# A change to a kernel

A Trainium2 kernel in raw Bass. Each change is traced through the code before it is run; then its result is given, and at the end why.

## The inputs

From the reference program:

~~~python
kernel_name = 'mk_recurrent_d1_jaxref_r4_ec16e7'
~~~

The reference program's inputs, by name, type and shape:

~~~text
L0_attn_x: float32 [8, 512, 512]
L0_attn_Wq: float32 [512, 512]
L0_attn_Wk: float32 [512, 128]
L0_attn_Wv: float32 [512, 128]
L0_attn_Wo: float32 [512, 512]
L0_attn_head_scales: float32 [8]
L0_ffn_gate_w: float32 [8, 512]
L0_ffn_W: float32 [512, 512]
L0_ffn_atoms: float32 [64, 4096]
L0_ffn_expert_atom_weights: float32 [8, 64]
L0_ffn_importance: float32 [8, 4096]
L0_ffn_mask_idx: int32 [4096]
~~~

## The kernel

This version passes the check below. Parts that the changes do not touch are left out, as marked.

~~~python
from contextlib import ExitStack
import concourse.bass as bass
from concourse import mybir
F32 = mybir.dt.float32
F32R = mybir.dt.float32r
BF16 = mybir.dt.bfloat16
I32 = mybir.dt.int32
U32 = mybir.dt.uint32
ALU = mybir.AluOpType
ACT = mybir.ActivationFunctionType
AX = mybir.AxisListType.X
P = 128
# ... lines 13 to 20 left out
E, A, NS = 8, 64, 4096
NSC = NS // P
TOPK = 2
NJ = TOPK * B * T // P + E
# ... lines 25 to 32 left out
NG = B * H
# ... lines 34 to 40 left out
def tile_at(g, r):
    for i in range(NI):
        n = batch_at(g, r + 2 * i)
        if n is not None:
# ... lines 45 to 48 left out
def _step_uses(g):
    uses = []
    for v, r in ((0, R_K0), (1, R_K1)):
        n = batch_at(g, r)
        if n is not None:
            uses += [("kh", n, v), ("kl", n, v)]
    n = batch_at(g, R_GEO)
    if n is not None:
        uses += [("tk", n), ("tq", n)]
    if route_at(g) is not None:
        uses += [("route", route_at(g))]
    t = tile_at(g, R_XT)
    if t is not None:
# ... lines 62 to 64 left out
    if t is not None:
        uses += [("pa", t)]
    t = tile_at(g, R_PB)
    if t is not None:
        uses += [("pb", t)]
    n = batch_at(g, R_MAX)
    if n is not None:
        uses += [("mm", n)]
    return uses
def route_at(g):
    return g // H if g >= 0 and g % H == 1 else None
# ... lines 76 to 83 left out
def build(nc, x, Wq, Wk, Wv, Wo, head_scales, gate_w, ffn_W, atoms, expert_atom_weights, importance,
# ... lines 85 to 89 left out
    upd_d = nc.dram_tensor("upd_d", (C * C + P, E), F32, kind="Internal").ap()
    x_f = x.rearrange("b t c -> (b t) c")
    out_f = out.rearrange("b t c -> (b t) c")
    with ExitStack() as ctx:
        def sem(name):
            return ctx.enter_context(nc.semaphore(name))
        def psum(name, shape, dt=F32):
            return ctx.enter_context(nc.psum_tensor(name, shape, dt))
        def keep(name, shape, dt=F32):
# ... lines 99 to 102 left out
        before = keep("before", [P, P], BF16)
# ... lines 104 to 121 left out
        UPD = keep("UPD", [P, NSC, E])
        DSTI = keep("DSTI", [P, NSC], I32)
        whole = ExitStack()
# ... lines 125 to 134 left out
        SIG = DP[:, 3 * NS:3 * NS + NSC * E]
# ... lines 136 to 159 left out
        idx_col = pb("idx_col", [P, NSC], I32)
        ibits = pb("ibits", [P, 2, NSC], I32)
        fcol = pb("fcol", [P, 4, NSC])
        idx_t = pb("idx_t", [NSC, 2, P], I32)
        UPR = pb("UPR", [P, NSC, 3, E], BF16)
# ... lines 165 to 190 left out
        TIX = rb("TIX", [P, 1], I32)
# ... lines 192 to 243 left out
        scv = [sb(f"scv{k}", [P, E]) for k in range(2)]
# ... lines 245 to 247 left out
        PL = cmpj[0:NJ].rearrange("j n e -> j (n e)")[:, 0:2 * P].rearrange("j (p e) -> j p e", e=2)
        TLI = keep("TLI", [P, NJ], I32)
        GL = keep("GL", [P, NJ])
        GI = [keep(f"GI{k}", [P, 1], I32) for k in range(4)]
        GG = [keep(f"GG{k}", [P, 1]) for k in range(2)]
        XG = [stage[k // 2][:].rearrange("p r e -> p (r e)")[:, k % 2 * C:(k % 2 + 1) * C] for k in range(4)]
        YG = [stage[2][:].rearrange("p r e -> p (r e)")[:, k * C:(k + 1) * C] for k in range(2)]
        XGTH = [keep(f"XGTH{k}", [P, NC, P], F32R) for k in range(2)]
        XGTL = [keep(f"XGTL{k}", [P, NC, P], F32R) for k in range(2)]
        experts = ExitStack()
        DPH = experts.enter_context(nc.sbuf_tensor("DPH", [P, NC * E * C], F32R))
        DPHv = DPH[:].rearrange("p (c e r) -> p c e r", c=NC, e=E)
        experts.close()
        WOR = AOL
        WOH = keep("WOH", [P, NC, C], F32R)
        WOL = keep("WOL", [P, NC, C], F32R)
        FI = [[keep(f"FI{k}{m}", [P, 1], I32) for m in range(TOPK)] for k in range(FS)]
        FY = [[keep(f"FY{k}{m}", [P, C]) for m in range(TOPK)] for k in range(FS)]
        FX = [keep(f"FX{k}", [P, C]) for k in range(FS)]
        FA = [keep(f"FA{k}", [P, C]) for k in range(FS)]
        FATH = [keep(f"FATH{k}", [P, NC, P], F32R) for k in range(2)]
        FATL = [keep(f"FATL{k}", [P, NC, P], F32R) for k in range(2)]
        FO = [keep(f"FO{k}", [P, C]) for k in range(FS)]
        early_in = sem("early_in")
        consts_in = sem("consts_in")
        late_in = sem("late_in")
        passed = sem("passed")
        weights_in = sem("weights_in")
        zero_made = sem("zero_made")
        zeroed = sem("zeroed")
        pre = {n: sem("pre_" + n) for n in ("pe", "act", "dve", "pool")}
        fills = sem("fills")
        x_in = [sem(f"x_in{k}") for k in range(2)]
        xn_out = [sem(f"xn_out{k}") for k in range(2)]
        ao_out = [sem(f"ao_out{k}") for k in range(2)]
        work_full = [sem(f"work_full{k}") for k in range(2)]
        work_free = [sem(f"work_free{k}") for k in range(2)]
        stats_made = sem("stats_made")
        bst_made = sem("bst_made")
        mv_made = sem("mv_made")
        rstd_made = sem("rstd_made")
        xn_made = sem("xn_made")
        xh_made = sem("xh_made")
        rope_parts = sem("rope_parts")
        top_made = sem("top_made")
        qk_made = sem("qk_made")
        khi_made = sem("khi_made")
        klo_made = sem("klo_made")
        qhi_made = sem("qhi_made")
        qlo_made = sem("qlo_made")
        geo_a = sem("geo_a")
        geo_cols = sem("geo_cols")
        kr_made = sem("kr_made")
        cum_made = sem("cum_made")
        qn_made = sem("qn_made")
        nmg_made = sem("nmg_made")
        kg_made = sem("kg_made")
        sc_full = sem("sc_full")
        gs_full = sem("gs_full")
        nm_made = sem("nm_made")
        l_made = sem("l_made")
        rl_made = sem("rl_made")
        rr_made = sem("rr_made")
        c_made = sem("c_made")
        ct_full = sem("ct_full")
        ct_made = sem("ct_made")
# ... lines 314 to 320 stand in the diff
        gate_in = sem("gate_in")
        gate_out = sem("gate_out")
        places = sem("places")
        prow_made = sem("prow_made")
        tix_made = sem("tix_made")
        posi_made = sem("posi_made")
        pl_rows = sem("pl_rows")
        pairs_out = sem("pairs_out")
        pairs_in = sem("pairs_in")
        lists_made = sem("lists_made")
        stage_in = [sem(f"stage_in{k}") for k in range(STAGES)]
        dp_made = sem("dp_made")
        gi_made = sem("gi_made")
        xg_in = [sem(f"xg_in{k}") for k in range(4)]
        xg_read = sem("xg_read")
        xgh_made = sem("xgh_made")
        xgt_made = sem("xgt_made")
        dph_made = sem("dph_made")
        dpl_made = sem("dpl_made")
        wo_in = sem("wo_in")
        wo_made = sem("wo_made")
        fah_made = sem("fah_made")
        gg_made = sem("gg_made")
        yg_made = sem("yg_made")
        y_full = sem("y_full")
        y_out = [sem(f"y_out{k}") for k in range(2)]
        fi_made = sem("fi_made")
        fy_in = [sem(f"fy_in{k}") for k in range(FS)]
        fx_in = [sem(f"fx_in{k}") for k in range(FS)]
        fa_in = [sem(f"fa_in{k}") for k in range(FS)]
        fa_read = sem("fa_read")
        fat_made = sem("fat_made")
        s_full = sem("s_full")
        z_made = sem("z_made")
        g_made = sem("g_made")
        sg_made = sem("sg_made")
        fo_made = sem("fo_made")
        out_out = [sem(f"out_out{k}") for k in range(FS)]
        block = ctx.enter_context(nc.Block())
        def work_wait(eng, sems, name):
            eng.wait_ge(sems[WHERE[name] % 2], WHERE[name] // 2 + 1)
        def work_emptied(eng, name):
            eng.wait_ge(work_free[WHERE[name] % 2], WHERE[name] // 2 + 2)
        def wsem(name, sems):
            return sems[WHERE[name] % 2]
        def wbank(name):
            return work[WHERE[name] % 2]
        EXPS = {"s3": 1, "s2": 2, "g3": 3, "s01": 5, "g2": 6, "g01": 8}
        DVE_SLOTS, DVE_SOFTMAX, DVE_WEIGHTS, DVE_VALUES, DVE_EARLIER, DVE_PLACES = 1, 5, 11, 23, 30, 37
        ACT_SUM, ACT_AWT, ACT_WEIGHTS, ACT_SIG = 1, 2, 4, 5
        PE_SLOTS, PE_AWT, PE_GATE, PE_IMP, PE_DELTA, PE_SUM, PE_COUNT = 1, 2, 3, 4, 5, 6, 7
        FILLS = 11
        DP_ORDER = [(c, r) for c in (3, 2, 0, 1) for r in range(NC)]
        LISTS = 3
        @block.sync
        def _(sp):
            for dst, src in ((ident[:], c_ident), (eaw[:], expert_atom_weights),
                             (idx_t[:, 0, :], mask_idx.rearrange("(n p) -> n p", p=P))):
                sp.dma_start(dst, src).then_inc(early_in, 16)
            sp.dma_start(X[0][:], x_f[0:P, :]).then_inc(x_in[0], 16)
            sp.dma_start(X[1][:], x_f[P:2 * P, :]).then_inc(x_in[1], 16)
            sp.dma_start(gw[:], gate_w).then_inc(weights_in, 16)
            for dst, src in ((WQ, Wq), (WKV[:, :, 0:KC], Wk), (WKV[:, :, KC:2 * KC], Wv)):
                sp.dma_start(dst, src.rearrange("(k p) n -> p k n", p=P)).then_inc(weights_in, 16)
            for dst, src in ((idx_row, mask_idx.rearrange("(a s) -> a s", a=1).broadcast_to((P, NS))),
                             (imp_sb, importance), (at_sb, atoms), (rope[:], c_rope.rearrange("p (a i d) -> p a i d", a=2, i=NI)),
                             (rows_f[:], c_rows), (hs[:, 1, :], head_scales.rearrange("(a h) -> a h", a=1).broadcast_to((P, H))),
                             (dirs[:], c_dirs.rearrange("p (a h d) -> p a h d", a=2, h=H)), (onehot[:], c_onehot)):
                sp.dma_start(dst, src).then_inc(consts_in, 16)
            sp.dma_start(WF[:], ffn_W.rearrange("(k p) c -> p k c", p=P)).then_inc(late_in, 16)
            def traffic(t):
                row = t * P
                sp.wait_ge(xn_made, t + 1)
                sp.dma_start(xn_d[row:row + P, :], XN[t % 2][:]).then_inc(xn_out[t % 2], 16)
                if t + 2 < NT:
                    sp.dma_start(X[t % 2][:], x_f[row + 2 * P:row + 3 * P, :]).then_inc(x_in[t % 2], 16)
            def heads_out(b, half):
                src = AOL[:] if b == B - 1 else AO
                cols = slice(half * (C // 2), (half + 1) * (C // 2))
                sp.wait_ge(ao_made, b * H + (half + 1) * REP)
                sp.dma_start(ao_d[b * T:b * T + T, cols].rearrange("(i p) c -> p i c", p=P), src[:, :, cols]) \
                    .then_inc(ao_out[half], 16)
            for i in range(NI):
                traffic(i)
                if i == 0:
                    sp.wait_ge(zero_made, 1)
                    sp.dma_start(pair_d.rearrange("(p n) e -> p (n e)", p=P), zsrc[:, 0:(E * CT + E) * 2]) \
                        .then_inc(zeroed, 16)
                for m in (2 * i, 2 * i + 1):
                    sp.dma_start(upd_d[m * 32768:(m + 1) * 32768, :].rearrange("(p n) e -> p (n e)", p=P),
                                 zsrc).then_inc(zeroed, 16)
            for g in range(FIRST, NG - H):
                if g > 0 and g % H == 0:
                    heads_out(g // H - 1, 1)
                t = tile_at(g, R_NORM)
                if t is not None:
                    traffic(t)
                if g % H == 4 and g > 0:
                    heads_out(g // H, 0)
            heads_out(B - 2, 1)
            for k in range(2):
# ... lines 422 to 428 stand in the diff
                    sp.wait_ge(dp_made, n - STAGES + 1)
                sp.dma_start(stage[n % STAGES][:], upd_d[c * P * C:(c + 1) * P * C, :]
                             .rearrange("(p r) e -> p r e", p=P)[:, r * P:(r + 1) * P, :]) \
                    .then_inc(stage_in[n % STAGES], 16)
            for half in range(2):
                heads_out(B - 1, half)
            for half in range(2):
                sp.wait_ge(ao_out[half], 16 * B)
            sp.dma_start(WOR[:], Wo.rearrange("(k p) n -> p k n", p=P)).then_inc(wo_in, 16)
            with sp.Fori(0, NJ // 2) as q:
                made = [sp.snap(q * 2 + (k + 3)) for k in range(2)]
                row = [sp.snap(q * (2 * P) + k * P) for k in range(2)]
                for k in range(2):
                    sp.wait_ge(yg_made, made[k])
                    sp.dma_start(y_d[bass.ds(row[k], P), :], YG[k]).then_inc(y_out[k], 16)
            sp.wait_ge(yg_made, NJ + 2)
            for k in range(FS):
                sp.dma_start(FA[k][:], ao_d[k * P:(k + 1) * P, :]).then_inc(fa_in[k], 16)
                sp.dma_start(FX[k][:], x_f[k * P:(k + 1) * P, :]).then_inc(fx_in[k], 16)
            with sp.Fori(1, NT // FS) as q:
                made = [sp.snap(q * FS + (k - FS + 1)) for k in range(FS)]
                row = [sp.snap(q * (FS * P) + k * P) for k in range(FS)]
                done = [sp.snap(q * (FS * P) + (k - FS) * P) for k in range(FS)]
                for k in range(FS):
                    sp.wait_ge(fa_read, made[k])
                    sp.dma_start(FA[k][:], ao_d[bass.ds(row[k], P), :]).then_inc(fa_in[k], 16)
                    sp.wait_ge(fo_made, made[k])
                    sp.dma_start(out_f[bass.ds(done[k], P), :], FO[k][:]).then_inc(out_out[k], 16)
                    sp.dma_start(FX[k][:], x_f[bass.ds(row[k], P), :]).then_inc(fx_in[k], 16)
            for k in range(FS):
                n = NT - FS + k
                sp.wait_ge(fo_made, n + 1)
                sp.dma_start(out_f[n * P:(n + 1) * P, :], FO[k][:]).then_inc(out_out[k], 16)
            for k in range(FS):
                sp.wait_ge(out_out[k], 16 * (NT // FS + 1))
        @block.gpsimd
        def _(pool):
            def low(n, i):
                q = QHL[n % 2]
                pool.wait_ge(khi_made, n * NI + (i + 1))
                pool.tensor_tensor(KLD[:, i, :, :, :],
                                   QK[:, i, QC:].rearrange("p (v d) -> p v d", v=KVH).unsqueeze(2)
                                   .broadcast_to((P, KVH, 2, DH)),
                                   KHD[:, i, :, :, :], op=ALU.subtract).then_inc(klo_made, 1)
                pool.wait_ge(qhi_made, n * NI + (i + 1))
                pool.tensor_tensor(q[:, i, :, 1, :], QK[:, i, 0:QC].rearrange("p (h d) -> p h d", h=H),
                                   q[:, i, :, 0, :], op=ALU.subtract).then_inc(qlo_made, 1)
            def inverse_deviation(t):
                pool.wait_ge(stats_made, t + 1)
# ... lines 478 to 491 stand in the diff
                    work_emptied(pool, ("tk", n))
                if g >= 2:
                    pool.wait_ge(gs_full, (g - 1) * 3)
                pool.tensor_scalar(KG[g % 2][0:24, :], KRX[n % 2][0:24, :], onehot[0:24, h:h + 1], None, ALU.mult) \
                    .then_inc(kg_made, 1)
            pool.memset(CTS[:], 0.0).then_inc(zero_made, 1)
            pool.memset(maskN[:], 0.0).then_inc(pre["pool"], 1)
            pool.memset(before[:], 1.0).then_inc(pre["pool"], 1)
            pool.wait_ge(pre["pool"], 2)
            pool.affine_select(out=maskN[:], in_=maskN[:], compare_op=ALU.is_ge, fill=NEG, base=0,
                               pattern=[[-1, P]], channel_multiplier=1).then_inc(fills, 1)
            pool.affine_select(out=before[:], in_=before[:], compare_op=ALU.is_gt, fill=0.0, base=0,
                               pattern=[[1, P]], channel_multiplier=-1).then_inc(fills, 1)
            for dst, value in ((ones_row[:], 1.0), (mhalf[:], -0.5), (TQ[:], 0.0), (TK[:], 0.0),
                               (QG[0][:].bitcast(F32), 0.0), (QG[1][:].bitcast(F32), 0.0),
                               (KG[0][:].bitcast(F32), 0.0), (KG[1][:].bitcast(F32), 0.0),
                               (CMX[:], 0.0)):
                pool.memset(dst, value).then_inc(fills, 1)
            pool.wait_ge(fills, FILLS)
            pool.sem_inc(z_made, FS)
            pool.sem_inc(xg_read, 4)
            for t in range(NI):
                inverse_deviation(t)
            for i in range(NI):
                low(0, i)
            one_head_rows(0)
            one_head_rows(1)
            inverse_deviation(NI)
            pool.wait_ge(zeroed, 16 * 9)
            pool.wait_ge(pre["dve"], DVE_PLACES)
            for c in range(NI):
                scatter(c)
            def scatter_pairs(b):
                pool.wait_ge(prow_made, b + 1)
                pool.sem_inc(passed, 1)
                for i in range(NI):
                    for m in range(TOPK):
                        pool.indirect_dma_start(
                            out=pair_d, out_offset=bass.IndirectOffsetOnAxis(ap=posb[:, b % 2, i, m:m + 1], axis=0),
                            in_=prow[:, b % 2, i, m, :], in_offset=None).then_inc(pairs_out, 16)
            for g in range(FIRST, NG):
                t = tile_at(g - 1, R_LEAD)
                if t is not None:
                    low(t // NI, t % NI)
                if 0 <= g < NG - 2:
                    one_head_rows(g + 2)
                t = tile_at(g, R_NORM)
                if t is not None and t + 1 < NT:
                    inverse_deviation(t + 1)
                if 0 <= g < NG - H and g % 2 == 0:
                    scatter(NI + g // 2)
                if g >= 0 and g % H == 3:
                    scatter_pairs(g // H)
            pool.wait_ge(tix_made, 1)
            pool.wait_ge(lists_made, 1)
            pool.wait_ge(pairs_out, 16 * TOPK * NT)
            pool.indirect_dma_start(
                out=PL.rearrange("j p e -> j (p e)"), out_offset=None, in_=pair_d.rearrange("(j p) e -> j (p e)", p=P),
                in_offset=bass.IndirectOffsetOnAxis(ap=TIX[0:NJ, 0:1], axis=0)).then_inc(pairs_in, 16)
            pool.wait_ge(dp_made, NC * NC)
            pool.wait_ge(l_made, NG * 8)
            pool.wait_ge(ao_made, B * H)
            pool.wait_ge(lists_made, LISTS)
            with pool.Fori(0, NJ // 4) as q:
                for k in range(4):
# ... lines 557 to 560 left out
                    pool.indirect_dma_start(
                        out=XG[k], out_offset=None, in_=xn_d,
                        in_offset=bass.IndirectOffsetOnAxis(ap=GI[k][:, 0:1], axis=0)).then_inc(xg_in[k], 16)
# ... lines 564 to 566 left out
            with pool.Fori(0, NT // FS) as q:
                for k in range(FS):
# ... lines 569 to 573 left out
                    for m in range(TOPK):
                        pool.indirect_dma_start(
                            out=FY[k][m][:], out_offset=None, in_=y_d,
                            in_offset=bass.IndirectOffsetOnAxis(ap=FI[k][m][:, 0:1], axis=0)).then_inc(fy_in[k], 16)
        @block.tensor
        def _(pe):
# ... lines 580 to 702 left out
            def step(g):
                ahead, now, behind = 0 <= g < NG - 1, g >= 0, g > 0
                if ahead:
                    scores(g + 1, "s3")
                if behind:
                    values(g - 1, 3)
                if ahead:
                    scores(g + 1, "s2")
                    rank_one(g + 1, "g3")
                if behind:
                    values(g - 1, 2)
                if ahead:
                    scores(g + 1, "s01")
                if now:
                    weight_rows(g, 0)
                if behind:
                    values(g - 1, 1)
                    values(g - 1, 0)
                if ahead:
                    rank_one(g + 1, "g2")
                if now:
                    weight_rows(g, 1)
                for v, r in ((0, R_K0), (1, R_K1)):
                    n = batch_at(g, r)
                    if n is not None:
                        k_rows(n, v)
                n = batch_at(g, R_GEO)
                if n is not None:
                    geo_rows(n)
                if route_at(g) is not None:
                    route_counts(route_at(g))
                t = tile_at(g, R_XT)
                if t is not None:
                    transpose_x(t)
                if ahead:
# ... lines 738 to 740 left out
                if now:
                    weight_rows(g, 2)
                if t is not None:
                    project_q(t)
                t = tile_at(g, R_PB)
                if t is not None:
                    project_rest(t)
                n = batch_at(g, R_MAX)
                if n is not None:
# ... lines 750 to 752 left out
            tr(SG[2][:, 0:NSC], idx_t[:, 1, :].bitcast(F32), NSC).then_inc(pre["pe"], 1)
# ... lines 754 to 767 left out
            for n in range(NSC):
                last = pe.transpose(SG[0][:, n * E:(n + 1) * E], imp_sb[:, n * P:(n + 1) * P], ident[A:A + E, A:A + E])
            last.then_inc(pre["pe"], 1)
            for n in range(NSC):
# ... lines 772 to 778 left out
            for n in range(NSC):
                m, o = n // (NSC // 2), n % (NSC // 2) * 3 * E
# ... lines 781 to 788 left out
            for n in range(NSC):
# ... lines 790 to 876 left out
            for k in range(FS):
                if k + 1 < FS:
                    out_rows(NT // FS - 1, k + 1)
                out_project(NT // FS - 1, k)
        @block.scalar
        def _(act):
            act.sem_inc(xgt_made, 2)
            def x_columns(t):
                name = ("xt", t)
                work_wait(act, work_full, name)
                act.activation(XTH[t % 2][:].rearrange("p c t -> p (c t)"), wbank(name)[:], ACT.Copy) \
                    .then_inc(xh_made, 1)
            def take_q(t):
                name = ("pa", t)
                if t >= 2:
                    act.wait_ge(qk_made, t - 1)
                work_wait(act, work_full, name)
                act.activation(QR[t % 2][:, 0:QC], wbank(name)[:, 0:QC], ACT.Copy).then_inc(wsem(name, work_free), 1)
            def take_rest(t):
                name, n, i = ("pb", t), t // NI, t % NI
                work_wait(act, work_full, name)
                src = wbank(name)
                act.activation(QR[t % 2][:, QC:QC + KC], src[:, 0:KC], ACT.Copy)
                act.activation(V[:, n % 3, i, :, :], src[:, KC:2 * KC].rearrange("p (v d) -> p v d", v=KVH), ACT.Copy)
                act.activation(LG[:, n % 2, i, :], src[:, 2 * KC:2 * KC + E], ACT.Copy) \
                    .then_inc(wsem(name, work_free), 1)
            def gate_exponential(n):
                act.wait_ge(gate_in, n + 1)
                act.activation(gd[:, 1, :], gd[:, 0, :], ACT.Exp).then_inc(gate_out, 1)
            def leading(n, i):
                act.wait_ge(qk_made, n * NI + (i + 1))
                act.activation(KHD[:, i, :, :, :].bitcast(F32R),
                               QK[:, i, QC:].rearrange("p (v d) -> p v d", v=KVH).unsqueeze(2)
                               .broadcast_to((P, KVH, 2, DH)), ACT.Copy).then_inc(khi_made, 1)
                act.activation(QHL[n % 2][:, i, :, 0, :].bitcast(F32R),
                               QK[:, i, 0:QC].rearrange("p (h d) -> p h d", h=H), ACT.Copy).then_inc(qhi_made, 1)
            def rows(name, dst, n):
                work_wait(act, work_full, name)
                return act.activation(dst, wbank(name)[0:n, :], ACT.Copy) \
                    .then_inc(wsem(name, work_free), 1)
            def geo_copies(n):
                rows(("tk", n), KRX[n % 2][:], 80)
                rows(("tq", n), QG[n % 2][0:24, :], 24)
            def k_copies(n, v):
                rows(("kh", n, v), K1[:, v, :], P)
                rows(("kl", n, v), K2[:, v, :], P)
            def exp_scores(g, i):
                act.wait_ge(nm_made, g * NI + {3: 1, 2: 2, 1: 4, 0: 4}[i])
                bank, at_ = {3: (0, 0), 2: (1, 0), 1: (0, 0), 0: (0, 2 * P)}[i]
                w = P * (i + 1)
                act.activation(PT[g % 2][:, OFF[i]:OFF[i] + w], SG[bank][:, at_:at_ + w], ACT.Exp,
                               bias=NM[:, g % 2, i:i + 1], accum_out=LS[:, g % 2, 0, i:i + 1]).then_inc(l_made, 1)
            def exp_rank_one(g, i):
                n, h = g // H, g % H
                if i == NI - 1 and h == 0:
                    act.wait_ge(nmg_made, n + 1)
                act.wait_ge(gs_full, g * 3 + {3: 1, 2: 2, 1: 3, 0: 3}[i])
                bank, at_ = {3: (2, 0), 2: (1, 0), 1: (2, 0), 0: (2, 2 * P)}[i]
                w = P * (i + 1)
                act.activation(GT[:, g % 2, OFF[i]:OFF[i] + w], SG[bank][:, at_:at_ + w], ACT.Exp,
                               bias=NMG[:, n % 2, i, h:h + 1], accum_out=LS[:, g % 2, 1, i:i + 1]).then_inc(l_made, 1)
            def take_weights(g, k):
                u = g * 3 + k
                at_, w = ((OFF[3], 512), (OFF[2], 384), (OFF[1], 384))[k]
                act.wait_ge(ct_full, u + 1)
# ... lines 942 to 959 stand in the diff
                    exp_rank_one(g + 1, 2)
                if now:
                    take_weights(g, 1)
                for v, r in ((0, R_K0), (1, R_K1)):
                    n = batch_at(g, r)
                    if n is not None:
                        k_copies(n, v)
                n = batch_at(g, R_GEO)
                if n is not None:
                    geo_copies(n)
                t = tile_at(g, R_XT)
                if t is not None:
                    x_columns(t)
                if ahead:
                    exp_rank_one(g + 1, 1)
                    exp_rank_one(g + 1, 0)
                if 0 <= g < NG - 2:
                    rows(("qt", g + 2), QT[g % 2][:], P)
                if now:
                    take_weights(g, 2)
                t = tile_at(g, R_LEAD)
                if t is not None:
                    leading(t // NI, t % NI)
                n = batch_at(g, R_CHOICES)
                if n is not None:
                    gate_exponential(n)
            act.wait_ge(pre["dve"], DVE_SOFTMAX - 2)
            act.activation(eaw[:], eaw[:], ACT.Exp, bias=est[:, 1:2], accum_out=est[:, 2:3]).then_inc(pre["act"], 1)
            act.wait_ge(pre["pe"], PE_AWT)
            act.activation(awT[:], SG[0][0:A, 0:E], ACT.Copy).then_inc(pre["act"], 1)
            act.wait_ge(weights_in, 16 * 4)
            act.activation(WXH[:, :, 0:QC], WQ, ACT.Copy, scale=DH ** -0.5).then_inc(pre["act"], 1)
            act.activation(WXH[:, :, QC:QC + 2 * KC], WKV, ACT.Copy).then_inc(pre["act"], 1)
            x_columns(0)
            x_columns(1)
            take_q(0)
            take_rest(0)
            act.wait_ge(pre["pe"], PE_IMP)
            act.activation(SIG, SG[0][:, 0:NSC * E], ACT.Exp, scale=-1.0).then_inc(pre["act"], 1)
            x_columns(2)
            take_q(1)
            take_rest(1)
            x_columns(3)
            take_q(2)
            take_rest(2)
            act.wait_ge(pre["pe"], PE_DELTA)
            leading(0, 0)
            take_q(3)
            take_rest(3)
            leading(0, 1)
            for k in range(NC):
                work_wait(act, work_full, ("w", k))
                act.activation(WT[:, k, :], wbank(("w", k))[:], ACT.Copy) \
                    .then_inc(wsem(("w", k), work_free), 1)
            leading(0, 2)
            leading(0, 3)
            act.wait_ge(fills, FILLS)
            geo_copies(0)
            k_copies(0, 0)
            k_copies(0, 1)
            for g in range(2):
                rows(("qt", g), QT[g][:], P)
            gate_exponential(0)
            exp_scores(0, 3)
            exp_scores(0, 2)
            exp_rank_one(0, 3)
            exp_scores(0, 1)
            exp_scores(0, 0)
            exp_rank_one(0, 2)
            exp_rank_one(0, 1)
            exp_rank_one(0, 0)
# ... lines 1031 to 1051 left out
        def _(dve):
# ... lines 1053 to 1061 left out
            def stats(t):
# ... lines 1063 to 1069 left out
                dve.tensor_scalar(veps[slot][:], mv[slot][:, 1:2], EPS, None, ALU.add).then_inc(stats_made, 1)
# ... lines 1071 to 1085 left out
            def rotate(t):
# ... lines 1087 to 1103 left out
                dve.tensor_tensor(QK[:, i, :].rearrange("p (h d) -> p h d", d=DH), rt1[:], rt2[:],
                                  op=ALU.add).then_inc(qk_made, 1)
# ... lines 1106 to 1158 left out
            def combine(g, i):
                cols = slice(OFF[i], OFF[i] + P * (i + 1))
                dve.scalar_tensor_tensor(PT[g % 2][:, cols], GT[:, g % 2, cols], RR[:, g % 2, i:i + 1], PT[g % 2][:, cols],
                                         ALU.mult, ALU.add).then_inc(c_made, 1)
            def take_values(g):
                b, h = g // H, g % H
                if h % REP == 0 and 0 < b < B - 1:
                    dve.wait_ge(ao_out[h // REP], b * 16)
                dve.wait_ge(o_full, g + 1)
                dst = AOL if b == B - 1 else AO
                dve.scalar_tensor_tensor(dst[:, :, h * DH:(h + 1) * DH], O[:], hs[:, 0, h:h + 1],
                                         RL[:, g % 3, 0, :].unsqueeze(2).broadcast_to((P, NI, DH)),
                                         ALU.mult, ALU.mult).then_inc(ao_made, 1)
# ... lines 1172 to 1193 left out
            def choices(n):
# ... lines 1195 to 1203 left out
                dve.tensor_tensor(CSB[:], OHB[:, :, 0, :], OHB[:, :, 1, :], op=ALU.add).then_inc(route_cs, 1)
            def take_counts(b):
                name = ("route", b)
                work_wait(dve, work_full, name)
                dve.tensor_copy(CNT[:].rearrange("p i e -> p (i e)"), wbank(name)[:, 0:(NI + 1) * E]) \
                    .then_inc(wsem(name, work_free), 1)
            def pair_rows(b):
# ... lines 1211 to 1213 left out
                dve.tensor_tensor(PB[:], CNT[:, 0:NI, :], RB[:].unsqueeze(1).broadcast_to((P, NI, E)),
                                  op=ALU.add).then_inc(places, 1)
                dve.tensor_scalar(gd[:, 2, :], gd[:, 1, :], 1.0, None, ALU.add).then_inc(places, 1)
# ... lines 1217 to 1219 left out
                dve.tensor_tensor(RB[:], RB[:], CNT[:, NI, :], op=ALU.add).then_inc(places, 1)
# ... lines 1221 to 1228 left out
            def expert_starts():
# ... lines 1230 to 1235 left out
                route(dve.memset(ones_f[:], 1.0))
                route(dve.tensor_tensor(padc[:, 0, :], RB[:], caps, op=ALU.subtract))
                route(dve.tensor_scalar(cnti[:, 0, :], padc[:, 0, :], float(P - 1), None, ALU.add))
                route(dve.tensor_scalar(cnti[:, 1, :], cnti[:, 0, :], -P, None, ALU.bitwise_and))
                route(dve.tensor_copy(padc[:, 1, :], cnti[:, 1, :]))
                route(dve.tensor_tensor_scan(padc[:, 2, :], ones_f[:], padc[:, 1, :], 0.0, ALU.mult, ALU.add))
                route(dve.tensor_tensor(padc[:, 3, :], padc[:, 2, :], padc[:, 1, :], op=ALU.subtract))
                route(dve.tensor_tensor(padc[:, 4, :], padc[:, 3, :], caps, op=ALU.subtract))
            def tile_rows():
                p128 = rows_f[:, NJ + 2 * E + 2:NJ + 2 * E + 3]
                route(dve.tensor_scalar(ecol[:, 0, :], padc[:, 2, :], p128, None, ALU.is_le))
                route(dve.reduce_sum(ec1[:, 0:1], ecol[:, 0, :], AX))
                route(dve.tensor_scalar(ec1[:, 1:2], ec1[:, 0:1], float(E - 1), None, ALU.min))
                route(dve.tensor_scalar(ecol[:, 1, :], enum, ec1[:, 1:2], None, ALU.is_equal))
                route(dve.tensor_tensor(ecol[:, 2, :], ecol[:, 1, :], padc[:, 4, :], op=ALU.mult))
                route(dve.reduce_sum(ec1[:, 2:3], ecol[:, 2, :], AX))
                route(dve.tensor_tensor(ec1[:, 3:4], p128, ec1[:, 2:3], op=ALU.subtract))
                dve.tensor_scalar(TIX[:], ec1[:, 3:4], 1.0 / P, None, ALU.mult).then_inc(tix_made, 1)
            def tile_experts():
                route(dve.tensor_tensor(cmpj[:], rows_f[:, 0:NJ].unsqueeze(2).broadcast_to((P, NJ, E)),
                                        padc[:, 2, :].unsqueeze(1).broadcast_to((P, NJ, E)), op=ALU.is_ge))
                route(dve.reduce_sum(ejf[:], cmpj[:], AX))
                dve.tensor_scalar(eji[:], ejf[:], float(E - 1), None, ALU.min).then_inc(lists_made, 1)
            def row_choices():
                route(dve.tensor_tensor(OH[:], IX[:, :, 0:TOPK].unsqueeze(3).broadcast_to((P, NT, TOPK, E)),
                                        enum.unsqueeze(1).unsqueeze(1).broadcast_to((P, NT, TOPK, E)),
                                        op=ALU.is_equal))
            def row_offsets():
                route(dve.tensor_tensor(OH[:], OH[:], padc[:, 4, :].unsqueeze(1).unsqueeze(1)
                                        .broadcast_to((P, NT, TOPK, E)), op=ALU.mult))
                route(dve.reduce_sum(posf[:], OH[:], AX))
            def row_places():
                route(dve.tensor_tensor(posf[:], posf[:], LPOS[:], op=ALU.add))
                dve.tensor_copy(posi[:], posf[:]).then_inc(posi_made, 1)
            def piece(n):
                c, r = DP_ORDER[n]
                if n == NC:
                    for half in range(2):
                        dve.wait_ge(ao_out[half], 16 * (B - 1))
                if n == 3 * NC:
                    work_wait(dve, work_full, ("qt", NG - 1))
                dve.wait_ge(stage_in[n % STAGES], 16 * (n // STAGES + 1))
                cols = slice(r * P, (r + 1) * P)
                dve.tensor_tensor(DPv[:, c, :, cols], stage[n % STAGES][:].rearrange("p r e -> p e r"),
                                  WT[:, c, cols].unsqueeze(1).broadcast_to((P, E, P)), op=ALU.add).then_inc(dp_made, 1)
            LATE_PIECES = {1: 2, 2: 1, 3: 1, 4: 3, 5: 3, 6: 3, 7: 2}
            def heads_step(g):
                b, h = g // H, g % H
                ahead, now, behind = 0 <= g < NG - 1, g >= 0, g > 0
                if now:
                    inverse_sums(g)
                if ahead:
                    row_max(g + 1, 3)
                if now:
                    ratios(g)
                    combine(g, 3)
                if ahead:
                    row_max(g + 1, 2)
                n = batch_at(g, R_GEO)
                if n is not None:
                    geo_columns(n)
                if now:
                    combine(g, 2)
                if ahead:
                    row_max(g + 1, 1)
                    row_max(g + 1, 0)
# ... lines 1302 to 1320 stand in the diff
                if n is not None:
                    geo_extremes(n)
                n = batch_at(g, R_MAX)
                if n is not None:
                    choose(n)
                    geo_maxima(n)
                n = batch_at(g, R_CHOICES)
                if n is not None:
                    choices(n)
                if b == B - 1:
                    if h == 3:
                        expert_starts()
                        tile_rows()
                        tile_experts()
                    done = sum(LATE_PIECES.get(m, 0) for m in range(h))
                    for m in range(LATE_PIECES.get(h, 0)):
                        piece(done + m)
            dve.wait_ge(early_in, 16 * 3)
            step(dve.tensor_copy(idx_t[:, 1, :].bitcast(F32), idx_t[:, 0, :]))
            step(dve.reduce_max(est[:, 0:1], eaw[:], AX))
            step(dve.tensor_scalar(est[:, 1:2], est[:, 0:1], -1.0, None, ALU.mult))
            dve.wait_ge(pre["act"], ACT_SUM)
            step(dve.reciprocal(est[:, 3:4], est[:, 2:3]))
            step(dve.tensor_scalar(eaw[:], eaw[:], est[:, 3:4], None, ALU.mult))
            assert count[0] == DVE_SOFTMAX
            dve.wait_ge(pre["pe"], PE_SLOTS)
            step(dve.tensor_copy(idx_col[:], SG[2][:, 0:NSC]))
            stats(0)
            normalise(0)
            dve.wait_ge(pre["act"], ACT_WEIGHTS)
            step(dve.scalar_tensor_tensor(WXL[:, :, 0:QC], WQ, DH ** -0.5, WXH[:, :, 0:QC].bitcast(F32),
                                          ALU.mult, ALU.subtract))
            step(dve.tensor_tensor(WXL[:, :, QC:QC + 2 * KC], WKV, WXH[:, :, QC:QC + 2 * KC].bitcast(F32),
                                   op=ALU.subtract))
            dve.wait_ge(pre["pe"], PE_GATE)
            gate_t = SG[2][:, 64:64 + NC * E].rearrange("p (k e) -> p k e", k=NC)
            step(dve.tensor_copy(WXH[:, :, WCOLS - E:WCOLS], gate_t))
            step(dve.tensor_tensor(WXL[:, :, WCOLS - E:WCOLS], gate_t, WXH[:, :, WCOLS - E:WCOLS].bitcast(F32),
                                   op=ALU.subtract))
            step(dve.tensor_copy(identb[:], ident[:]))
            assert count[0] == DVE_WEIGHTS
            low_x(0)
            normalise(1)
            low_x(1)
            dve.wait_ge(consts_in, 16 * 8)
            step(dve.tensor_scalar(hs[:, 0, :], hs[:, 1, :], -1.0, 1.0, ALU.mult, ALU.add))
            step(dve.tensor_scalar(hs[:, 0, :], hs[:, 0, :], 1e-30, None, ALU.add))
            step(dve.reciprocal(hs[:, 2, :], hs[:, 0, :]))
            step(dve.tensor_tensor(hs[:, 2, :], hs[:, 2, :], hs[:, 1, :], op=ALU.mult))
            step(dve.tensor_tensor(EQ.rearrange("p (n s) -> p n s", n=NSC),
                                   idx_row.rearrange("p (n s) -> p n s", n=NSC),
                                   idx_col[:].unsqueeze(2).broadcast_to((P, NSC, P)), op=ALU.is_equal))
            normalise(2)
            dve.wait_ge(pre["act"], ACT_SIG)
            step(dve.tensor_scalar(SIG, SIG, 1.0, None, ALU.add))
            step(dve.reciprocal(SIG, SIG))
            dve.wait_ge(pre["pe"], PE_DELTA)
            step(dve.tensor_tensor(UPD[:].rearrange("p n e -> p (n e)"), SG[1][:, 0:NSC * E], SIG, op=ALU.mult))
            rest = SIG.rearrange("p (n e) -> p n e", e=E)
            step(dve.tensor_copy(UPR[:, :, 0, :], UPD[:]))
            step(dve.tensor_tensor(rest, UPD[:], UPR[:, :, 0, :], op=ALU.subtract))
            step(dve.tensor_copy(UPR[:, :, 1, :], rest))
            step(dve.tensor_tensor(UPR[:, :, 2, :], rest, UPR[:, :, 1, :], op=ALU.subtract))
            assert count[0] == DVE_VALUES
            low_x(2)
# ... lines 1386 to 1389 left out
            for m in range(2):
                sums = SG[m][:, 0:NSC // 2 * 3 * E].rearrange("p (n a e) -> p n a e", a=3, e=E)
                half = UPD[:, m * (NSC // 2):(m + 1) * (NSC // 2), :]
                step(dve.tensor_copy(half, sums[:, :, 0, :]))
                step(dve.tensor_tensor(half, half, sums[:, :, 1, :], op=ALU.add))
                step(dve.tensor_tensor(half, half, sums[:, :, 2, :], op=ALU.add))
            step(dve.tensor_tensor(EQB.rearrange("p (n s) -> p n s", n=NSC), EQ.rearrange("p (n s) -> p n s", n=NSC),
                                   before[:].unsqueeze(1).broadcast_to((P, NSC, P)), op=ALU.mult))
# ... lines 1398 to 1403 left out
            step(dve.tensor_tensor(fcol[:, 0, :], ibits[:, 0, :], ibits[:, 1, :], op=ALU.add))
            step(dve.tensor_scalar(fcol[:, 2, :], fcol[:, 0, :], -1.0, rows_f[:, NJ + E + 1:NJ + E + 2],
                                   ALU.mult, ALU.add))
            dve.wait_ge(pre["pe"], PE_COUNT)
            step(dve.scalar_tensor_tensor(fcol[:, 3, :], SG[1][:, 0:NSC], 1.0, fcol[:, 2, :], ALU.min, ALU.mult))
            step(dve.tensor_tensor(fcol[:, 0, :], fcol[:, 0, :], fcol[:, 3, :], op=ALU.add))
            step(dve.tensor_copy(DSTI[:], fcol[:, 0, :]))
            assert count[0] == DVE_PLACES
            step(dve.tensor_scalar(tokn[:], rows_f[:, 0:NT], rows_f[:, NJ + E:NJ + E + 1], None, ALU.add))
# ... lines 1413 to 1424 left out
            take_values(NG - 1)
# ... lines 1426 to 1468 left out
            def mixed(q, k):
# ... lines 1470 to 1477 left out
                dve.tensor_tensor(FO[k][:], FY[k][0][:], FY[k][1][:], op=ALU.add).then_inc(z_made, 1)
            def finished(q, k):
# ... lines 1480 to 1484 left out
                dve.tensor_tensor(FO[k][:], FO[k][:], FX[k][:], op=ALU.add).then_inc(fo_made, 1)
# ... lines 1486 to 1535 left out
~~~

## The check

Each version is built for the chip and then run in the instruction-level simulator with its race detector on. The run must end, and the outputs must be finite and agree with the reference within bounds. A version can fail by a data race, a semaphore race, a deadlock, NaN or inf, wrong values, a read of memory that it has not written, or a refusal by the build. The simulator fills memory that was never written with NaN and refuses most reads of bytes that still belong to an earlier tile.

## Change 1, to the kernel above

~~~diff
--- before.py
+++ after.py
@@ -314,7 +314,7 @@
         o_full = sem("o_full")
         ao_made = sem("ao_made")
         sc_slot = sem("sc_slot")
-        scattered = sem("scattered")
+        scattered = [sem(f"scattered{k}") for k in range(2)]
         routing = sem("routing")
         route_cs = sem("route_cs")
         oh_made = sem("oh_made")
@@ -422,7 +422,8 @@
                 sp.wait_ge(xn_out[k], 16 * (NT // 2 + 1))
                 sp.wait_ge(x_in[k], 16 * (NT // 2))
             sp.wait_ge(rstd_made, NT)
-            sp.wait_ge(scattered, 16 * NSC)
+            for k in range(2):
+                sp.wait_ge(scattered[k], 16 * (NSC // 2))
             work_wait(sp, work_full, ("qt", (B - 1) * H + 2))
             for n, (c, r) in enumerate(DP_ORDER):
                 if n >= STAGES:
@@ -478,14 +479,15 @@
                 pool.tensor_tensor(rstd[t % 2][:], veps[t % 2][:], mhalf[:], op=ALU.pow).then_inc(rstd_made, 1)
             def scatter(c):
                 idx, val = DSTI[:, c:c + 1], UPD[:, c, :]
+                if c >= 2:
+                    pool.wait_ge(scattered[c % 2], 16 * (c // 2))
                 pool.tensor_copy(sci[c % 2][:], idx).then_inc(sc_slot, 1)
                 pool.tensor_copy(scv[c % 2][:], val).then_inc(sc_slot, 1)
                 pool.wait_ge(sc_slot, 2 * (c + 1))
                 pool.sem_inc(passed, 1)
                 pool.indirect_dma_start(
                     out=upd_d, out_offset=bass.IndirectOffsetOnAxis(ap=sci[c % 2][:, 0:1], axis=0),
-                    in_=scv[c % 2][:], in_offset=None, compute_op=ALU.add).then_inc(scattered, 16)
-                pool.wait_ge(scattered, 16 * (c + 1))
+                    in_=scv[c % 2][:], in_offset=None, compute_op=ALU.add).then_inc(scattered[c % 2], 16)
             def one_head_rows(g):
                 n, h = g // H, g % H
                 if h == 0:
@@ -942,18 +944,18 @@
                 act.activation(CTS[:, g % 2, at_:at_ + w], CB[u % 2][:, 0:w], ACT.Copy).then_inc(ct_made, 1)
             def step(g):
                 ahead, now = 0 <= g < NG - 1, g >= 0
+                if ahead:
+                    exp_scores(g + 1, 3)
+                    exp_scores(g + 1, 2)
+                    exp_rank_one(g + 1, 3)
+                if now:
+                    take_weights(g, 0)
                 t = tile_at(g - 1, R_XT)
                 if t is not None:
                     take_q(t)
                 t = tile_at(g - 1, R_PB)
                 if t is not None:
                     take_rest(t)
-                if ahead:
-                    exp_scores(g + 1, 3)
-                    exp_scores(g + 1, 2)
-                    exp_rank_one(g + 1, 3)
-                if now:
-                    take_weights(g, 0)
                 if ahead:
                     exp_scores(g + 1, 1)
                     exp_scores(g + 1, 0)
@@ -1302,19 +1304,19 @@
                 if now:
                     combine(g, 1)
                     combine(g, 0)
-                if behind:
-                    take_values(g - 1)
+                if route_at(g) is not None:
+                    take_counts(b)
                 t = tile_at(g, R_XT)
                 if t is not None:
                     low_x(t)
+                if behind:
+                    take_values(g - 1)
                 t = tile_at(g, R_ROPE)
                 if t is not None:
                     rotate(t)
                 t = tile_at(g, R_NORM)
                 if t is not None:
                     normalise(t)
-                if route_at(g) is not None:
-                    take_counts(b)
                 if g >= 0 and h == R_PAIRS - H:
                     pair_rows(b)
                 n = batch_at(g, R_GEO)
~~~

### Trace

1. Hunks in order.
   - `scattered` becomes two semaphores.
   - Sync waits for `16 * (NSC // 2)` on each.
   - `scatter(c)` waits for scatter c-2 before filling `sci`/`scv` slot c%2, and no longer waits for its own DMA.
   - ScalarE `step` runs `take_q`/`take_rest` after three exps and `take_weights(g, 0)`. This touches `QR`, `V`, `LG` and the work banks.
   - VectorE `heads_step` runs `take_counts`, then `low_x`, then `take_values(g - 1)`. This touches `CNT`, work banks, `O` and `AO`/`AOL`.

2. Semaphore counts. NSC = 4096/128 = 32, so each semaphore receives 16 increments of 16, which is 256. Sync waits for 256 on both, so the totals agree. Scatter 0 and 1 do not wait. Scatter 2 waits `scattered[0] >= 16`, scatter 17 waits `scattered[1] >= 128`, and scatter 31 waits `scattered[1] >= 240`. When scatter c waits, only c-2 and its predecessors have incremented that semaphore. No other DMA can fill the count, so no semaphore race arises.

3. Staging slots. Scatter 2's `pool.tensor_copy(sci[c % 2][:], idx)` overwrites slot 0 after DMA 0 has landed completely. `pool.wait_ge(sc_slot, 2 * (c + 1))` orders both copies before the DMA. Slot reuse closes on those lines.

4. The DRAM destination. Formerly `pool.wait_ge(scattered, 16 * (c + 1))` ended every scatter, so DMA c+1 was issued after DMA c landed. Now DMA 1 goes out with DMA 0 possibly in flight, DMA 17 with 16, and DMA 31 with 30. All carry `compute_op=ALU.add` into `upd_d`. The Trainium skill's DMA page says an accumulate reads its destination and writes it later, nothing holds the bytes in between, and the earlier DMA's semaphore must be awaited. It also says that one queue does not order two DMAs.

5. Can chunks c and c+1 name the same row? The duplicate handling compares `idx_row.rearrange("p (n s) -> p n s", n=NSC)` with `idx_col[:].unsqueeze(2)`, so index n meets only the 128 entries of its own chunk. `EQB` and the count therefore detect repeats inside a chunk only. A repeat across chunks keeps its real row in both DMAs, and the add into `upd_d` is what combines them. Repeats inside a chunk move `DSTI` to a value from one per-partition column of `rows_f`, the same for every chunk. With `upd_d` having `C * C + P` rows, these appear to be spare rows, which adjacent chunks can also share at equal p.

6. Do the inputs repeat? `setup_inputs` is not printed. The zeroing covers 8 × 32768 = 262144 rows. If 4096 indices were uniform draws, adjacent chunks would share 31 × 128 × 128 / 262144, about two rows in all. Distinct indices would share none. `scatter_pairs` already keeps several indirect writes to `pair_d` in flight, so overlapping whole-tensor operands alone need not be reported. Those are plain writes to separate places and do not excuse an accumulate. The finding is an unordered read-modify-write pair on `upd_d`, dependent on rows or on how widely the detector takes the operand.

7. ScalarE order: can the later `take_q` starve something? `take_weights(g, 0)` waits for `ct_full` from `weight_rows(g, 0)`. the PE step that stands before `k_rows`, the first printed work-bank use, so the bank release by the moved `take_q`/`take_rest` is not needed first. The two `exp_scores` need `row_max(g + 1, ...)` and the weights need the combines, which VectorE issues before `rotate`. If rotation of a tile came in the same step as its projection, a cycle would arise; the `R_` constants are left out, so that part stays open. With rotation one step later it closes.

8. VectorE order: does `take_counts` wait for anything after it? `route_counts` follows `values(g-1, 0)` and `weight_rows(g, 1)` on PE. Those values need `O` emptied of g-2, done a step earlier. The combines for g precede the wait. `low_x` needs `xt`, transposed after the route matmuls, and `x_columns`, reached after `take_weights(g, 1)`. Neither printed chain needs `take_values(g - 1)`. The bodies of `values` and `low_x` are left out.

9. `CNT` and `AO`. `take_counts` runs at h = 1 in the same step as before, so `pair_rows` of another step keeps its order on VectorE. `take_values` still waits `o_full >= g + 1` and the `ao_out` count at its own trip. Nothing changes there.

10. Weighing. The counts and slots are sound, and the two reorders show no cycle in the printed lines. The removed wait was the only order between successive accumulates, and duplicates across chunks are not removed. A data race on `upd_d` is the likeliest first failure; a pass needs disjoint adjacent chunks. A deadlock through the unseen `R_ROPE` ranks well behind.

Verdict before the run: it fails with a data race (chance of passing: 34 in 100).

### Result

The version failed with a data race.

~~~text
RaceCondition: Single-core race (core 0)
READ(upd_d) without proper synchronization with prior op WRITE(upd_d) that updates scattered0 to 144, but this READ only waited on scattered0 >= 128. Both are SDMA packets (numbered per (queue, engine) ring, over the whole run, in the order their producers registered them): prior is packet #40 on SWDGE queue 0 (qPoolDynamic) engine 14; current is packet #41 on SWDGE queue 0 (qPoolDynamic) engine 0: different SDMA engines of one queue, and nothing but a waited semaphore orders packets across engines. Remedy: wait the earlier DMA's semaphore before issuing the later one, or keep every packet of  [cut]
Prior Instruction I-778 :  PL DMACopy out=[dt.float32@upd_d_set:[[8, 262272], [1, 8]]] in=[dt.float32@scv0_set:[[8, 128], [1, 8]], dt.int32@sci0_set:[[1, 128], [1, 1]], R[Pool_last_index_776]] queue=qPoolDynamic mode=Copy oob_is_err=True cce_op=AluOpType.add single_packet=False ant_dge_precooked=False  update:S[scattered0]+=16
Current Instruction I-796 :  PL DMACopy out=[dt.float32@upd_d_set:[[8, 262272], [1, 8]]] in=[dt.float32@scv1_set:[[8, 128], [1, 8]], dt.int32@sci1_set:[[1, 128], [1, 1]], R[Pool_last_index_794]] queue=qPoolDynamic mode=Copy oob_is_err=True cce_op=AluOpType.add single_packet=False ant_dge_precooked=False  update:S[scattered1]+=16
~~~

## Trying a fix

Step 4 found it: `scattered0` reaching 144 is the prior DMA 16, and the current DMA 17 had waited only for 128. The message, cut in its remedy, reports accumulates into `upd_d` on engines 14 and 0. Each needs its predecessor's full count before issue; staging may stay earlier.

~~~diff
--- before.py
+++ after.py
@@ -485,4 +485,6 @@
                 pool.tensor_copy(scv[c % 2][:], val).then_inc(sc_slot, 1)
                 pool.wait_ge(sc_slot, 2 * (c + 1))
+                if c >= 1:
+                    pool.wait_ge(scattered[(c - 1) % 2], 16 * ((c + 1) // 2))
                 pool.sem_inc(passed, 1)
                 pool.indirect_dma_start(
~~~

Scatter 17 now waits for `scattered[0] >= 144`, scatter 31 for `scattered[0] >= 256`, so every accumulate follows the previous landing. The only later increment of a waited semaphore comes after its wait, so counts stay exact and no circular wait arises. Staging copies still precede that wait. The remaining risk is a hidden fault in the ScalarE or VectorE reorder, above all in the last batch; the printed chains show none, so a pass is likely. Chance of passing: 88 in 100.

The patched version passed the check.

The run confirms that the third wait, on scatter c-1's semaphore, removes the reported race, and that both reorders pass with it; neither was run alone, and the patched version was not run on a chip. It cures the fault. The overlap of successive accumulates is given up. Staging and other Pool work may still run beside a DMA. The wait under `if c >= 2:` is now redundant. No other printed place needs mending.

## Why change 1 failed

The rule is the one on the Trainium skill's DMA page: an accumulate reads its destination and writes it later, so another access that may touch the same bytes must await its full completion count. Before the change, `pool.wait_ge(scattered, 16 * (c + 1))` at the end of each scatter supplied that. By the same page a chip can lose an addition where the two chunks share a row. Earlier adjacent pairs went unreported, so a row shared by the chunks of scatters 16 and 17 is likely; the inputs are not printed.

The trace in hindsight. Steps 4 and 5 decided it and hold. Recounted: 16 increments of 16 give 256 on each semaphore, and 31 × 128 × 128 / 262144 is about 1.9; the message's 262272 rows equal 262144 + 128.

Step 6 left open whether rows repeat; the report, at scatters 16 and 17 rather than 0 and 1, likely answers yes. Steps 7 and 8 rested on left-out constants and bodies. The patched version keeps both reorders and passes, so in the simulator the suspected `R_ROPE` cycle does not occur. Step 9's words "of another step" rest on the unprinted `R_PAIRS`, but its conclusion does not: `pair_rows` stands after `take_counts` in `heads_step` before and after the change.

To carry over. When an accumulating DMA's completion wait is split over alternating semaphores to recycle staging slots, check that each accumulate is still ordered after the landing of every earlier one that may touch the same destination bytes, not merely after the last user of its slot.
